# Transformer attention layer with normalisation, rotary embedding and low-rank adapter output

A Trainium2 kernel in raw Bass for eight cores, and a series of changes to it. Each change is traced through the code, then its result is given.

Five engine programs run side by side and are ordered only by semaphores: GpSimd loads activations and weights, SyncE moves tiles to and from DRAM scratch, and TensorE, VectorE and ScalarE compute. The first phase takes eight token groups through a ring of twelve `xr` slots, and TensorE forms keys and values in eight passes per group while VectorE centres, takes statistics and rotates. The attention phase runs 576 steps: TensorE issues `scores`, filler matmuls for the next head's queries or, in the last head, for the adapter, `av` and `rows`, ScalarE exponentiates into four `pbuf` slots, and VectorE masks, adds pairs in `quad` and normalises each tile. The last phase accumulates the output in eight PSUM banks, `obank`, and VectorE adds residual and bias before the store.

## The inputs

The reference program's inputs, by name, type and shape, before any split over the cores:

~~~text
L0_attn_x: float32 [2, 4096, 4096]
L0_attn_w_qkv: float32 [6144, 4096]
L0_attn_w_o: float32 [4096, 4096]
L0_ffn_gate: float32 [8, 16]
L0_ffn_kernel: float32 [4096, 4096]
L0_ffn_bias: float32 [4096]
L0_ffn_lora_A: float32 [16, 32, 4096]
L0_ffn_lora_B: float32 [16, 4096, 32]
L0_ffn_lora_A_shared: float32 [32, 4096]
L0_ffn_lora_B_shared: float32 [4096, 32]
~~~

## The kernel

This version passes the check below. Parts that the changes do not touch are left out, as marked.

~~~python
import numpy as np
import ml_dtypes
import concourse.bass as bass
import concourse.mybir as mybir
from contextlib import ExitStack
from concourse.bass_utils import run_bass_kernel_spmd
F32 = mybir.dt.float32
BF16 = mybir.dt.bfloat16
AF = mybir.ActivationFunctionType
ALU = mybir.AluOpType
bfdt = ml_dtypes.bfloat16
D = 4096
S = 4096
NH = 32
KVH = 8
HD = 128
CH = 512
TOWN = 1024
RANK = 32
NLORA = 16
NRTOT = NLORA * RANK
SHIFT = 12.0
SCALE = float(1.0 / np.sqrt(128.0))
EPS = 1e-5
NG = 8
NPASS = 8 * NG
RING = 12
NT = 8
STEPS = 72
NS = KVH * STEPS
KB = 1024
STEP = []
TILE_FIRST = []
TILE_LAST = []
for _i in range(NT):
# ... lines 36 to 38 left out
    TILE_LAST.append(len(STEP) - 1)
def last_step(tile):
    return (tile // NT) * STEPS + TILE_LAST[tile % NT]
def masks_upto(s):
    h, r = s // STEPS, s % STEPS
    return 2 * NT * h + sum(1 for x in STEP[:r + 1] if x[2] >= 0)
def build_program():
    nc = bass.Bass("TRN2", target_bir_lowering=False)
    dram = nc.dram_tensor
    def inp(name, shape, dt=F32):
        return dram(name, shape, dt, kind="ExternalInput").ap()
# ... lines 50 to 74 left out
    sc_v = dram("sc_v", [KVH, 128, 32, HD], BF16, kind="Internal").ap()
    sc_a = dram("sc_a", [KVH, 128, NT, CH], BF16, kind="Internal").ap()
    stack = ExitStack()
    def sem(name):
        return stack.enter_context(nc.semaphore(name))
    def sems(name, n):
        return [sem(f"{name}{i}") for i in range(n)]
    base = 16512
    def at(name, off, shape, dt):
        return nc.alloc_sbuf_tensor_at(name, [128] + shape, dt, offset=base + off)
    RA, RB, RC, RD = 0, 64 * KB, 128 * KB, 176 * KB
# ... lines 86 to 89 left out
    vbuf = [at(f"vb{i}", RB + 16 * KB * i + 8 * KB, [32, HD], BF16) for i in range(2)]
    qbuf = [at(f"qb{i}", RB + 32 * KB + 8 * KB * i, [NT, 4, 128], BF16) for i in range(2)]
    pbuf = at("pb", RB + 48 * KB, [4, 2, CH], BF16)
    prs = at("prs", RB + 56 * KB, [2, CH], BF16)
    pq = [at(f"pq{i}", RB + 58 * KB + KB * i, [CH], BF16) for i in range(2)]
    attnT = at("attnT", RB, [KVH, NT, 4, 128], BF16)
    xr = [at(f"xr{i}", RC + 4 * KB * i, [4, CH], BF16) for i in range(RING)]
    sq = [at(f"sq{i}", RC + 4 * KB * (8 + i), [4, CH], BF16) for i in range(4)]
    wqb = [at(f"wqb{i}", RC + 8 * KB * i, [32, 128], BF16) for i in range(6)]
# ... lines 99 to 118 left out
    sel = at("sel_s", RD + 29 * KB + 1280, [32], F32)
    stat = at("stat", RD + 29 * KB + 1408, [32, 2], F32)
    rtok = at("rtok", RD + 29 * KB + 1664, [32], F32)
    bnst = at("bnst", RD + 29 * KB + 1792, [8, 6], F32)
    lnv = at("lnv", RD + 29 * KB + 1984, [4], F32)
    cst = at("cst_s", RD + 29 * KB + 2016, [2], F32)
    csq = at("csq", RD, [2, TOWN], BF16)
    rinv = [at(f"rinv{i}", RD + 4 * KB + 2 * KB * i, [CH], F32) for i in range(2)]
    qeo = [at(f"qeo{i}", RD + 10 * KB + 2 * KB * i, [2, CH], BF16) for i in range(2)]
    aout = [at(f"aout{i}", RD + 14 * KB + KB * i, [CH], BF16) for i in range(2)]
# ... lines 129 to 137 left out
    pt = [nc.alloc_psum_tensor(f"pt{i}", [128, 2, CH], F32) for i in range(4)]
    p_sc = [pt[0], pt[1]]
    p_av = [pt[2][:, 0, :], pt[2][:, 1, :]]
    p_rs = pt[3][:, 0, :]
    p_q = pt[3][:, 1, :]
    obank = [pt[3][:, 1, :], pt[0][:, 0, :], pt[0][:, 1, :], pt[1][:, 0, :],
             pt[1][:, 1, :], pt[2][:, 0, :], pt[3][:, 0, :], pt[2][:, 1, :]]
    c_ld = sem("c_ld")
    x_ld = sems("x_ld", RING)
    wk_ld = sems("wk_ld", 8)
    wv_ld = sems("wv_ld", 8)
    cs_ld = sem("cs_ld")
    xt_ld = sems("xt_ld", 4)
    k_st, v_st = sems("k_st", 2), sems("v_st", 2)
    s_sum0, s_xc, s_sq, s_sqmm, s_var0 = (sem("sum0_ready"), sem("x_centred"), sem("squares_ready"),
                                          sem("squares_summed"), sem("var0_summed"))
    s_r0, s_col0, s_rt0 = sem("rstd0_ready"), sem("columns0_ready"), sem("columns0_copied")
    s_xfree, s_pass, s_ev = sem("x_chunk_free"), sem("pass_summed"), sem("pass_evicted")
    s_eofree, s_rope, s_crs = sem("eo_free"), sem("k_roped"), sem("cos_scaled")
    s_bn, s_var, s_rt = sem("stats_taken"), sem("var_ready"), sem("rstd_ready")
    s_dm, s_mb, s_dr, s_rb = sem("mean_diag"), sem("mean_spread"), sem("rstd_diag"), sem("rstd_spread")
    s_dgo, s_ob, s_oc = sem("own_diag"), sem("own_spread"), sem("own_copied")
    xo_ld = sems("xo_ld", 8)
    s_xn = sem("xn_ready")
    v_step = sem("ve_step")
    wq_ld = sems("wq_ld", 6)
    csq_ld, mask_ld, gm_ld = sem("csq_ld"), sem("mask_ld"), sem("gm_ld")
    kv_ld = sems("kv_ld", 2)
    s_qmm, s_qev, s_qrope = sem("q_summed"), sem("q_evicted"), sem("q_roped")
    q_sh = [[sems(f"q_sh{b}{t}_", 2) for t in range(2)] for b in range(2)]
    s_sc, s_exp, s_mask, s_av = sem("scores_ready"), sem("exp_ready"), sem("mask_done"), sem("av_added")
    s_quad, s_rw, s_rcp = sem("quad_ready"), sem("rows_summed"), sem("rows_copied")
    s_rinv, s_norm = sem("rinv_ready"), sem("attn_normed")
    a_st = sems("a_st", 2)
    aall_ld, as_ld = sem("aall_ld"), sem("as_ld")
    s_axz = sem("ax_zeroed")
    at_ld = sems("at_ld", KVH)
    w_ld = sems("w_ld", 6)
    s_wfree = sem("w_piece_free")
    ball_ld, bs_ld, bias_ld = sems("ball_ld", 2), sems("bs_ld", 2), sems("bias_ld", 2)
    s_bmm, s_bev = sem("beff_summed"), sem("beff_evicted")
    res_ld, o_st = sems("res_ld", 4), sems("o_st", 4)
    s_o, s_oev, s_out = sem("out_summed"), sem("out_evicted"), sem("out_ready")
    NLG = 10
    NQG = 8 * KVH
    def q_group_end(j):
        if j < NQG:
            return (j // 8 - 1) * STEPS + 9 * (j % 8) + 7
        k = j - NQG
        if k < 8:
            return (KVH - 1) * STEPS + 3 * k + 1
        return (KVH - 1) * STEPS + 24 + 9 * (k - 8) + 7
    def gpsimd_prog(g):
        def chunk_free(n):
            if n % 8 < 7:
                g.wait_ge(s_xfree, 7 * (n // 8) + n % 8 + 1)
            else:
                g.wait_ge(s_pass, 8 * (n // 8 + 1))
        def load_x(n):
            grp, c = n // 8, n % 8
            if 8 <= n < RING:
                g.wait_ge(s_var0, 1)
            if n >= RING:
                chunk_free(n - RING)
            g.dma_start(out=xr[n % RING][:], in_=i_xg[grp, c]).then_inc(x_ld[n % RING], 16)
        for n in range(8):
            load_x(n)
        for k in range(4):
            for z in range(2):
                g.dma_start(out=wk[:, k, 16 * z:16 * z + 16, :], in_=i_wk[k, :, 16 * z:16 * z + 16, :]
                            ).then_inc(wk_ld[2 * k + z], 16)
            if k == 0:
                g.dma_start(out=kcs[:], in_=i_cs[0]).then_inc(cs_ld, 16)
        for k in range(8):
            g.dma_start(out=wv[:, 4 * k:4 * k + 4, :], in_=i_wv[k]).then_inc(wv_ld[k], 16)
        for n in range(8, 8 * NG):
            if n % 8 == 4:
                grp = n // 8
                g.wait_ge(s_crs, grp)
                g.dma_start(out=kcs[:], in_=i_cs[grp]).then_inc(cs_ld, 16)
            load_x(n)
        for k in range(8):
            g.wait_ge(s_pass, 8 * (NG - 1) + k // 2 + 1)
            g.dma_start(out=xn[:, 4 * k:4 * k + 4, :], in_=i_xo[k]).then_inc(xo_ld[k], 16)
        def load_wq(w):
            slot = (w + 2) % 6
            if w < 6:
                chunk_free({0: 55, 1: 55, 2: 59, 3: 59, 4: 63, 5: 63}[w])
            else:
                o = w - 6
                g.wait_ge(s_qmm, 8 * (o // 4) + 4 + o % 4 + 1)
            g.dma_start(out=wqb[slot][:], in_=i_wq[w]).then_inc(wq_ld[slot], 16)
# ... lines 230 to 243 left out
        def load_b(oc):
            z = oc % 2
            if oc == 0:
                g.wait_ge(s_qrope, 4 * KVH)
            elif oc == 1:
                g.wait_ge(s_norm, NT * KVH)
            else:
                g.wait_ge(s_bmm, oc - 1)
                g.wait_ge(s_o, 8 * (oc - 1))
            g.dma_start(out=ball[z][:], in_=i_ball[oc]).then_inc(ball_ld[z], 16)
            for t in range(2):
                g.dma_start(out=b96[z][64:96, t, :], in_=i_bs[:, oc * CH:(oc + 1) * CH]).then_inc(bs_ld[z], 16)
        load_b(0)
        for w in range(64):
# ... lines 258 to 262 left out
            if w >= 6:
                g.wait_ge(s_wfree, w - 5)
            src = i_kern[oc, pc] if pc < 4 else i_wo[oc, pc - 4]
            g.dma_start(out=wr[w % 6][:], in_=src).then_inc(w_ld[w % 6], 16)
            if pc == 6 and oc + 1 < 8:
                load_b(oc + 1)
    def sync_prog(s):
        for dst, src in ((ident, i_ident), (onesf, i_onesf), (onesb, i_onesb), (sel, i_sel), (cst, i_cst)):
            s.dma_start(out=dst[:], in_=src).then_inc(c_ld, 16)
        def load_tok(n):
            tile, pc = 4 + n // 8, n % 8
            if n >= 4:
                s.wait_ge(s_bn, n - 3)
            s.dma_start(out=xtok[n % 4][:], in_=i_xtok[tile * 128:(tile + 1) * 128, pc * CH:(pc + 1) * CH]
                        ).then_inc(xt_ld[n % 4], 16)
        def store_k(grp, q):
            idx = 4 * grp + q
            s.wait_ge(s_rope, idx + 1)
            s.dma_start(out=sc_k[q].rearrange("h p t -> p h t")[:, :, grp * CH:(grp + 1) * CH],
                        in_=kout[idx % 2][:]).then_inc(k_st[idx % 2], 16)
        def store_v(tile):
            s.wait_ge(s_ev, 8 * (tile // 4) + 4 + tile % 4 + 1)
            s.dma_start(out=sc_v.rearrange("k p t d -> p k t d")[:, :, tile, :],
                        in_=vout[tile % 2][:]).then_inc(v_st[tile % 2], 16)
        s.wait_ge(wk_ld[5], 16)
        for grp in range(NG):
            if grp + 1 < NG:
                n0 = 32 * grp
                for k in range(32):
                    load_tok(n0 + k)
                    if k in (9, 15, 21, 27):
                        store_k(grp, (k - 9) // 6)
            else:
                for q in range(4):
                    store_k(grp, q)
            for t in range(4):
                store_v(4 * grp + t)
        def load_kv(h):
            z = h % 2
            if h >= 2:
                s.wait_ge(s_av, STEPS * (h - 1))
            for half in range(2):
                s.dma_start(out=kbuf[z][64 * half:64 * half + 64, :],
                            in_=sc_k[h // 2, half, 64 * (h % 2):64 * (h % 2) + 64, :]).then_inc(kv_ld[z], 16)
            s.dma_start(out=vbuf[z][:], in_=sc_v[h]).then_inc(kv_ld[z], 16)
        def shuffle(pi):
            h, t, pr = pi // 4, (pi // 2) % 2, pi % 2
            z = h % 2
            s.wait_ge(s_qrope, pi + 1)
            if h >= 2:
                s.wait_ge(s_sc, STEPS * (h - 1))
            for hd in range(2):
                for half in range(2):
                    s.dma_start(out=qbuf[z][64 * half:64 * half + 64, 4 * t:4 * t + 4, 2 * pr + hd, :],
                                in_=qeo[pi % 2][64 * hd:64 * hd + 64, half, :].rearrange("p (a m) -> p a m", a=4)
                                ).then_inc(q_sh[z][t][pr], 16)
        def store_a(tile):
            s.wait_ge(s_norm, tile + 1)
            s.dma_start(out=sc_a[tile // NT, :, tile % NT, :], in_=aout[tile % 2][:]).then_inc(a_st[tile % 2], 16)
        def load_at(k):
            s.wait_ge(a_st[0], 16 * 4 * (k + 1))
            s.wait_ge(a_st[1], 16 * 4 * (k + 1))
            s.dma_start(out=attnT[:, k, :, :, :], in_=sc_a[k].rearrange("p i (a m) -> p i a m", a=4)
                        ).then_inc(at_ld[k], 16)
# ... lines 327 to 335 left out
        for st in range(NS + 6):
# ... lines 337 to 345 left out
            if st == (KVH - 1) * STEPS + 8:
                s.wait_ge(s_av, STEPS * (KVH - 1))
                for k in (0, 1, 4):
                    load_at(k)
        s.wait_ge(s_av, NS)
        s.wait_ge(s_rw, NS // 2)
        for k in (2, 3, 5, 6, 7):
            load_at(k)
        def load_res(r):
            oc, tile = r // 8, r % 8
            if r >= 4:
                s.wait_ge(o_st[r % 4], 16 * (r // 4))
            s.dma_start(out=res[r % 4][:], in_=i_xres[tile * 128:(tile + 1) * 128, oc * CH:(oc + 1) * CH]
                        ).then_inc(res_ld[r % 4], 16)
        def load_bias(oc):
            if oc >= 2:
                s.wait_ge(s_out, 8 * (oc - 1))
            s.dma_start(out=bias[oc % 2][:], in_=i_bias[:, oc * CH:(oc + 1) * CH]).then_inc(bias_ld[oc % 2], 16)
        s.wait_ge(s_norm, NT * KVH)
        for z in range(2):
            for t in range(2):
# ... lines 367 to 372 left out
        for r in range(64):
# ... lines 374 to 377 left out
            s.dma_start(out=o_out[tile * 128:(tile + 1) * 128, oc * CH:(oc + 1) * CH],
                        in_=res[r % 4][:]).then_inc(o_st[r % 4], 16)
            if tile == 7 and oc + 2 < 8:
                load_bias(oc + 2)
        for z in range(4):
            s.wait_ge(o_st[z], 16 * 16)
    def tensor_prog(t):
        t.wait_ge(c_ld, 80)
        for c in range(8):
            t.wait_ge(x_ld[c], 16)
            for a in range(4):
                mm = t.matmul(pt[3][:, 0, :], onesb[:], xr[c][:, a, :], start=(c == 0 and a == 0),
                              stop=(c == 7 and a == 3))
        mm.then_inc(s_sum0, 1)
        for c in range(8):
            t.wait_ge(s_sq, c + 1)
            for a in range(4):
                mm = t.matmul(pt[3][:, 1, :], onesb[:], sq[c % 4][:, a, :], start=(c == 0 and a == 0),
                              stop=(c == 7 and a == 3))
            if c < 7:
                mm.then_inc(s_sqmm, 1)
            else:
                mm.then_inc(s_var0, 1)
        def spread_mean(grp):
            t.wait_ge(s_dm, grp)
            t.matmul(pt[3][:, 0, :], onesf[:], diag[:], start=True, stop=True).then_inc(s_mb, 1)
        def spread_rstd(grp):
            t.wait_ge(s_dr, grp)
            t.matmul(pt[3][:, 1, :], onesf[:], diag[:], start=True, stop=True).then_inc(s_rb, 1)
        for grp in range(NG):
            for q in range(8):
                ps = 8 * grp + q
                bank = pt[ps % 3]
                if q == 7 and grp + 1 < NG:
                    spread_mean(grp + 1)
                if grp == 0 and q == 2:
                    t.wait_ge(s_r0, 2)
                    for k in range(4):
# ... lines 416 to 419 left out
                    mm.then_inc(s_col0, 1)
                if grp == NG - 1 and q in (1, 2):
                    t.wait_ge(s_dgo, 2 * q)
                    if q == 2:
# ... lines 424 to 428 left out
                for dc in range(32):
                    n = 8 * grp + dc // 4
                    x = xr[n % RING]
                    if q == 0 and dc % 4 == 0:
                        t.wait_ge(s_xc, n + 1)
                    if q < 4:
                        if grp == 0 and dc % 16 == 0:
                            t.wait_ge(wk_ld[2 * q + dc // 16], 16)
                        for half in range(2):
                            mm = t.matmul(bank[:, half, :], wk[:, q, dc, half * 128:(half + 1) * 128], x[:, dc % 4, :],
                                          start=(dc == 0), stop=(dc == 31))
                    else:
                        if grp == 0 and q == 4 and dc % 4 == 0:
                            t.wait_ge(wv_ld[dc // 4], 16)
                        tile = q - 4
                        for half in range(2):
                            mm = t.matmul(bank[:, half, :], x[:, dc % 4, tile * 128:(tile + 1) * 128],
                                          wv[:, dc, half * CH:(half + 1) * CH], start=(dc == 0), stop=(dc == 31))
                            if q == 7 and dc % 4 == 3 and dc < 31 and half == 1:
                                mm.then_inc(s_xfree, 1)
                mm.then_inc(s_pass, 1)
            if grp + 1 < NG:
                spread_rstd(grp + 1)
        def q_mm(j, bank, dcs):
            h, half, b = j // 8, (j // 4) % 2, j % 4
            w = 4 * h + b
            slot = (w + 2) % 6
            if dcs[0] == 0 and half == 0:
                t.wait_ge(wq_ld[slot], 16 * (w // 6 + 1))
            for dc in dcs:
                if j == 0 and dc % 4 == 0:
                    t.wait_ge(s_xn, dc // 4 + 1)
                mm = t.matmul(bank, wqb[slot][:, dc, :], xn[:, dc, half * CH:(half + 1) * CH],
                              start=(dc == 0), stop=(dc == 31))
            if dcs[-1] == 31:
                mm.then_inc(s_qmm, 1)
        for j in range(8):
            if j >= 2:
                t.wait_ge(s_qev, j - 1)
            q_mm(j, p_q if j % 2 == 0 else p_rs, range(32))
        def scores(s):
            h, r = s // STEPS, s % STEPS
            i, p, dg = STEP[r]
            z = h % 2
            if r == 0:
                t.wait_ge(kv_ld[z], 48 * (h // 2 + 1))
            if p == 0 and i % 4 == 0:
                for pr in range(2):
                    t.wait_ge(q_sh[z][i // 4][pr], 64 * (h // 2 + 1))
            if s >= 2:
                t.wait_ge(s_exp, s - 1)
            else:
                t.wait_ge(s_ev, NPASS)
            for k in range(2):
                kt = 2 * p + k
                mm = t.matmul(p_sc[s % 2][:, k, :], kbuf[z][:, kt * 128:(kt + 1) * 128], qbuf[z][:, i, :, :],
                              start=True, stop=True)
            mm.then_inc(s_sc, 1)
        def a_mm(k, half):
            if k == 0 and half == 0:
                t.wait_ge(aall_ld, 16)
                t.wait_ge(gm_ld, 16)
            for c in range(2 * half, 2 * half + 2):
                dc = 4 * k + c
                for ch in range(4):
                    mm = t.matmul(p_q[:, c * 128:(c + 1) * 128], aall[:, ch, dc * 128:(dc + 1) * 128], gm[:, ch, :],
                                  start=(ch == 0), stop=(ch == 3))
            if half == 1:
                mm.then_inc(s_qmm, 1)
        def ax_mm(half, dcs):
            if dcs[0] == 0:
                t.wait_ge(as_ld, 32)
            for dc in dcs:
                mm = t.matmul(p_q[0:96, :], a96[:, dc, half, :], xn[:, dc, half * CH:(half + 1) * CH],
                              start=(dc == 0), stop=(dc == 31))
            if dcs[-1] == 31:
                mm.then_inc(s_qmm, 1)
        def fillers(s):
            h, r = s // STEPS, s % STEPS
            if h < KVH - 1:
                pos = r % 9
                if pos == 8:
                    return
                j = 8 * (h + 1) + r // 9
                if pos == 0:
                    t.wait_ge(s_qev, j)
                q_mm(j, p_q, range(4 * pos, 4 * pos + 4))
            elif r < 24:
                k, pos = r // 3, r % 3
                if pos == 2:
                    return
                if pos == 0:
                    t.wait_ge(s_qev, NQG + k)
                a_mm(k, pos)
            elif r < 42:
                half, pos = (r - 24) // 9, (r - 24) % 9
                if pos == 8:
                    return
                if pos == 0:
                    t.wait_ge(s_qev, NQG + 8 + half)
                ax_mm(half, range(4 * pos, 4 * pos + 4))
        def av(s):
            h, r = s // STEPS, s % STEPS
            i, p, dg = STEP[r]
            tile = NT * h + i
            if dg >= 0:
                t.wait_ge(s_mask, masks_upto(s))
            else:
                t.wait_ge(s_exp, s + 1)
            if p == 0 and tile >= 2:
                t.wait_ge(s_norm, tile - 1)
            for k in range(2):
                kt = 2 * p + k
                mm = t.matmul(p_av[tile % 2], vbuf[h % 2][:, kt, :], pbuf[:, s % 4, k, :],
                              start=(p == 0 and k == 0), stop=(p == 2 * i + 1 and k == 1))
            mm.then_inc(s_av, 1)
        def rows(qd):
            s = 2 * qd
            h, r = s // STEPS, s % STEPS
            i, p, _ = STEP[r]
            tile = NT * h + i
            t.wait_ge(s_quad, qd + 1)
            if p == 0 and tile >= 1:
                t.wait_ge(s_rcp, tile)
            t.matmul(p_rs, onesb[:], pq[qd % 2][:], start=(p == 0), stop=(p == 2 * i)).then_inc(s_rw, 1)
        t.wait_ge(s_qev, 8)
        scores(0)
        for s in range(NS):
            if s + 1 < NS:
                scores(s + 1)
            fillers(s)
            if s > 0:
                av(s - 1)
            if s % 2 == 0 and s > 0:
                rows(s // 2 - 1)
        av(NS - 1)
        rows(NS // 2 - 1)
        def beff(oc):
            t.wait_ge(ball_ld[oc % 2], 16 * (oc // 2 + 1))
            if oc > 0:
                t.wait_ge(s_oev, 8 * oc)
            else:
                t.wait_ge(s_norm, NT * KVH)
            for ch in range(4):
                mm = t.matmul(obank[7], gm[:, ch, :], ball[oc % 2][:, ch, :], start=(ch == 0), stop=(ch == 3))
            mm.then_inc(s_bmm, 1)
        for oc in range(8):
            for pc in range(8):
                w = 8 * oc + pc
                t.wait_ge(w_ld[w % 6], 16 * (w // 6 + 1))
                for tile in range(8):
                    if pc == 0:
                        if tile == 4:
                            beff(oc)
                        if tile == 7:
                            t.wait_ge(s_bev, oc + 1)
                        elif oc > 0:
                            t.wait_ge(s_oev, 8 * (oc - 1) + tile + 1)
                        elif tile == 0:
                            t.wait_ge(s_qev, NQG + NLG)
                        elif tile == 1:
                            t.wait_ge(s_exp, NS)
                        elif tile == 5:
                            t.wait_ge(s_norm, NT * KVH - 1)
                        elif tile == 6:
                            t.wait_ge(s_rcp, NT * KVH)
                    for k in range(8):
                        dc = 8 * pc + k
                        if pc < 4:
                            lhs = xn[:, dc, tile * 128:(tile + 1) * 128]
                        else:
                            hd = dc - 32
                            if oc == 0 and tile == 0 and hd % 4 == 0:
                                t.wait_ge(at_ld[hd // 4], 16)
                            lhs = attnT[:, hd // 4, tile, hd % 4, :]
                        mm = t.matmul(obank[tile], lhs, wr[w % 6][:, k, :], start=(dc == 0), stop=False)
                    if pc < 7:
                        if tile == 7:
                            mm.then_inc(s_wfree, 1)
                    else:
                        if tile == 7:
                            mm.then_inc(s_wfree, 1)
                        if tile == 0:
                            t.wait_ge(bs_ld[oc % 2], 32 * (oc // 2 + 1))
# ... lines 613 to 615 left out
    def vector_prog(v):
        done = [0]
        def step(op):
            op.then_inc(v_step, 1)
            done[0] += 1
        def own():
            v.wait_ge(v_step, done[0])
        v.wait_ge(c_ld, 80)
        def centre(n):
            x = xr[n % RING]
            v.wait_ge(x_ld[n % RING], 16 * (n // RING + 1))
            v.tensor_tensor(x[:], x[:], m_bc[:].unsqueeze(1).to_broadcast([128, 4, CH]), ALU.subtract
                            ).then_inc(s_xc, 1)
        def scale_cos(grp):
            v.wait_ge(cs_ld, 16 * (grp + 1))
            if grp == 0:
                v.wait_ge(s_r0, 2)
                r = r_bc0[:]
            else:
                v.wait_ge(s_rb, grp)
                r = pt[3][:, 1, :]
            if grp > 0:
                v.wait_ge(s_rope, 4 * grp)
            v.tensor_tensor(crs[:], kcs[:], r.unsqueeze(1).to_broadcast([128, 2, CH]), ALU.mult).then_inc(s_crs, 1)
        def rope(cos, sin, dst, dst_free, eo_free, ready):
            step(v.tensor_tensor(tt1[:], eo[:], cos.unsqueeze(1).to_broadcast([128, 2, CH]), ALU.mult))
            v.tensor_tensor(tt2[:], eo[:], sin.unsqueeze(1).to_broadcast([128, 2, CH]), ALU.mult
                            ).then_inc(eo_free[0], 1)
            v.wait_ge(eo_free[0], eo_free[1])
            own()
            if dst_free is not None:
                v.wait_ge(dst_free[0], dst_free[1])
            step(v.tensor_tensor(dst[:, 0, :], tt1[:, 0, :], tt2[:, 1, :], ALU.subtract))
            own()
            v.tensor_tensor(dst[:, 1, :], tt1[:, 1, :], tt2[:, 0, :], ALU.add).then_inc(ready[0], 1)
            v.wait_ge(ready[0], ready[1])
        def rope_k(grp, q):
            idx = 4 * grp + q
            v.wait_ge(s_ev, 8 * grp + q + 1)
            v.wait_ge(s_crs, grp + 1)
            rope(crs[:, 0, :], crs[:, 1, :], kout[idx % 2],
                 (k_st[idx % 2], 16 * (idx // 2)) if idx >= 2 else None, (s_eofree, idx + 1), (s_rope, idx + 1))
        def stats(n):
            tile, pc = 4 + n // 8, n % 8
            v.wait_ge(xt_ld[n % 4], 16 * (n // 4 + 1))
            if pc == 0 and n > 0:
                own()
            v.bn_stats(bnst[:, pc, :], xtok[n % 4][:]).then_inc(s_bn, 1)
            if pc == 7:
                v.wait_ge(s_bn, n + 1)
                if n % 32 < 31:
                    step(v.bn_aggr(stat[:, tile, :], bnst[:]))
                else:
                    v.bn_aggr(stat[:, tile, :], bnst[:]).then_inc(s_var, 1)
                    v.wait_ge(s_var, n // 32 + 1)
                    own()
        def mean_of(t0, n, width):
            return stat[:, t0:t0 + n, 0:1].to_broadcast([128, n, width])
        def rstd_of(t0, n, width):
            return rtok[:, t0:t0 + n].unsqueeze(2).to_broadcast([128, n, width])
        v.wait_ge(s_sum0, 1)
        step(v.tensor_scalar(m_bc[:], pt[3][:, 0, :], 1.0 / D, None, ALU.mult))
        own()
        for n in range(8):
            centre(n)
        for grp in range(NG):
            if grp > 0:
                for n in range(8 * grp + 4, 8 * grp + 8):
                    centre(n)
            scale_cos(grp)
            if grp == NG - 1:
                for z in range(2):
                    v.tensor_tensor(dgo[z][:], sel[:].unsqueeze(1).to_broadcast([128, 16, 32]),
                                    mean_of(16 * z, 16, 32), ALU.mult).then_inc(s_dgo, 1)
            for q in range(4):
# ... lines 691 to 693 left out
                rope_k(grp, q)
                if grp == 0 and q == 2:
                    v.wait_ge(s_col0, 1)
                    step(v.tensor_copy(stat[:, 0:4, 0], pt[3][:, 0, 0:4]))
                    v.tensor_copy(rtok[:, 0:4], pt[3][:, 1, 0:4]).then_inc(s_rt0, 1)
                if grp == NG - 1:
                    if q == 0:
# ... lines 701 to 703 left out
                        for z in range(2):
                            v.tensor_tensor(dgo[z][:], sel[:].unsqueeze(1).to_broadcast([128, 16, 32]),
                                            rstd_of(16 * z, 16, 32), ALU.mult).then_inc(s_dgo, 1)
                    else:
                        if q == 1:
                            v.wait_ge(s_ob, 4)
# ... lines 710 to 712 left out
                        for k in (2 * q - 2, 2 * q - 1):
                            normalise(v, step, own, k)
            if grp + 1 < NG:
                for k in range(24, 32):
# ... lines 717 to 720 left out
                v.wait_ge(s_mb, grp + 1)
                step(v.tensor_copy(m_bc[:], pt[3][:, 0, :]))
                v.wait_ge(s_rt, grp + 1)
                v.tensor_tensor(diag[:], ident[:].unsqueeze(1).to_broadcast([128, 4, 128]), rstd_of(t0, 4, 128),
# ... lines 725 to 728 left out
        for k in (6, 7):
            normalise(v, step, own, k)
        v.wait_ge(csq_ld, 16)
        def rope_q(pi):
            h, half, pr = pi // 4, (pi // 2) % 2, pi % 2
            v.wait_ge(s_qev, 2 * pi + 2)
            free = None
            if pi >= 2:
                o = pi - 2
                free = (q_sh[(o // 4) % 2][(o // 2) % 2][o % 2], 64 * (o // 8 + 1))
            rope(csq[:, 0, half * CH:(half + 1) * CH], csq[:, 1, half * CH:(half + 1) * CH], qeo[pi % 2],
                 free, (s_eofree, 4 * NG + pi + 1), (s_qrope, pi + 1))
# ... lines 741 to 745 left out
        def mask(s):
            i, p, dg = STEP[s % STEPS]
            v.wait_ge(s_exp, s + 1)
            pb = pbuf[:, s % 4, :, :].rearrange("p k (a m) -> p k a m", a=4)
            v.tensor_tensor(pb, pb, dmask[:, 2 * dg:2 * dg + 2, :].unsqueeze(2).to_broadcast([128, 2, 4, 128]),
                            ALU.mult).then_inc(s_mask, 1)
        def quad(qd):
            s = 2 * qd
            v.wait_ge(s_exp, s + 2)
            if STEP[s % STEPS][2] >= 0:
                v.wait_ge(s_mask, masks_upto(s + 1))
            own()
            step(v.tensor_tensor(prs[:], pbuf[:, s % 4, :, :], pbuf[:, s % 4 + 1, :, :], ALU.add))
            own()
            if qd >= 2:
                v.wait_ge(s_rw, qd - 1)
            v.tensor_tensor(pq[qd % 2][:], prs[:, 0, :], prs[:, 1, :], ALU.add).then_inc(s_quad, 1)
            v.wait_ge(s_quad, qd + 1)
        def normalise_attn(tile):
            ls = last_step(tile)
            v.wait_ge(s_rcp, tile + 1)
            v.wait_ge(s_av, ls + 1)
            v.reciprocal(rinv[tile % 2][:], rinv[tile % 2][:]).then_inc(s_rinv, 1)
            v.wait_ge(s_rinv, tile + 1)
            if tile >= 2:
                v.wait_ge(a_st[tile % 2], 16 * (tile // 2))
            v.tensor_tensor(aout[tile % 2][:], p_av[tile % 2], rinv[tile % 2][:], ALU.mult).then_inc(s_norm, 1)
        for s in range(NS):
            if STEP[s % STEPS][2] >= 0:
                mask(s)
            for tile in range(NT * KVH):
                if tile % NT == 0 and s == last_step(tile) + 3:
                    normalise_attn(tile)
            if s % 2 == 1:
                quad(s // 2)
            for tile in range(NT * KVH):
                if tile % NT != 0 and s == last_step(tile) + 2:
                    normalise_attn(tile)
            for pi in range(4, 4 * KVH):
                if s == q_group_end(2 * pi + 1) + 2:
                    rope_q(pi)
            if s == (KVH - 1) * STEPS + 12:
                v.memset(ax96[:], 0.0).then_inc(s_axz, 1)
        normalise_attn(NT * KVH - 1)
        for r in range(64):
            oc, tile = r // 8, r % 8
            v.wait_ge(s_o, r + 1)
            v.wait_ge(res_ld[r % 4], 16 * (r // 4 + 1))
            v.tensor_tensor(res[r % 4][:], obank[tile], res[r % 4][:], ALU.add).then_inc(s_oev, 1)
            if tile == 0:
                v.wait_ge(bias_ld[oc % 2], 16 * (oc // 2 + 1))
            v.wait_ge(s_oev, r + 1)
            v.tensor_tensor(res[r % 4][:], res[r % 4][:], bias[oc % 2][:], ALU.add).then_inc(s_out, 1)
    def normalise(v, step, own, k):
        x = xn[:, 4 * k:4 * k + 4, :]
        v.wait_ge(xo_ld[k], 16)
        step(v.tensor_tensor(x, x, own_m[:].unsqueeze(1).to_broadcast([128, 4, TOWN]), ALU.subtract))
        own()
        v.tensor_tensor(x, x, own_r[:].unsqueeze(1).to_broadcast([128, 4, TOWN]), ALU.mult).then_inc(s_xn, 1)
    def scalar_prog(a):
# ... lines 806 to 816 left out
        for grp in range(NG):
            for q in range(8):
                ps = 8 * grp + q
                a.wait_ge(s_pass, ps + 1)
                if q < 4:
                    idx = 4 * grp + q
                    if idx > 0:
                        a.wait_ge(s_eofree, idx)
                    a.copy(eo[:], pt[ps % 3][:]).then_inc(s_ev, 1)
                else:
                    tile = 4 * grp + q - 4
                    if tile >= 2:
                        a.wait_ge(v_st[tile % 2], 16 * (tile // 2))
                    if q == 4:
                        if grp == 0:
                            a.wait_ge(s_rt0, 1)
                        else:
                            a.wait_ge(s_rt, grp)
                    a.activation(vout[tile % 2][:].rearrange("p k d -> p (k d)"),
                                 pt[ps % 3][:].rearrange("p a n -> p (a n)"), AF.Copy,
                                 scale=rtok[:, tile:tile + 1]).then_inc(s_ev, 1)
                if q == 5 and grp + 1 < NG:
                    t0 = 4 * (grp + 1)
                    a.wait_ge(s_var, grp + 1)
                    a.activation(lnv[:], stat[:, t0:t0 + 4, 1], AF.Ln, bias=EPS).then_inc(s_lnv, 1)
                    a.wait_ge(s_lnv, grp + 1)
                    a.activation(rtok[:, t0:t0 + 4], lnv[:], AF.Exp, scale=-0.5).then_inc(s_rt, 1)
        def evict_q(j):
            pi, half = j // 2, j % 2
            a.wait_ge(s_qmm, j + 1)
            if half == 0:
                a.wait_ge(s_eofree, 4 * NG + pi)
            bank = p_rs if j < 8 and j % 2 == 1 else p_q
            a.copy(eo[:, half, :], bank).then_inc(s_qev, 1)
        for j in range(8):
            evict_q(j)
        def evict_a(k):
            a.wait_ge(s_qmm, NQG + k + 1)
            a.copy(a96[:, 4 * k:4 * k + 4, :, 0:64],
                   p_q.rearrange("p (c t l) -> p c t l", c=4, t=2)).then_inc(s_qev, 1)
        def evict_ax(half):
            a.wait_ge(s_qmm, NQG + 8 + half + 1)
            if half == 0:
                a.wait_ge(s_axz, 1)
            c0 = half * CH
            a.copy(ax96[0:32, c0:c0 + 256], p_q[0:32, 0:256])
            a.copy(ax96[32:64, c0 + 256:c0 + CH], p_q[32:64, 256:CH])
            a.copy(ax96[64:96, c0:c0 + CH], p_q[64:96, :]).then_inc(s_qev, 1)
        def copy_rows(tile):
            a.wait_ge(s_rw, last_step(tile) // 2 + 1)
            if tile >= 2:
                a.wait_ge(s_norm, tile - 1)
            a.copy(rinv[tile % 2][:], p_rs).then_inc(s_rcp, 1)
        for s in range(NS):
            a.wait_ge(s_sc, s + 1)
            if s >= 4:
                a.wait_ge(s_av, s - 3)
                a.wait_ge(s_quad, (s - 4) // 2 + 1)
            a.activation(pbuf[:, s % 4, :, :], p_sc[s % 2][:], AF.Exp, scale=SCALE, bias=-SHIFT).then_inc(s_exp, 1)
            for j in range(8, NQG):
                if s == q_group_end(j) + 1:
                    evict_q(j)
            for k in range(NLG):
                if s == q_group_end(NQG + k) + 1:
                    if k < 8:
                        evict_a(k)
                    else:
                        evict_ax(k - 8)
            for tile in range(NT * KVH):
                if s == last_step(tile) + 2:
                    copy_rows(tile)
        copy_rows(NT * KVH - 1)
        for oc in range(8):
            a.wait_ge(s_bmm, oc + 1)
            if oc >= 2:
                a.wait_ge(s_o, 8 * (oc - 1))
            a.copy(b96[oc % 2][0:64, 0, :], obank[7][0:64, :])
            a.copy(b96[oc % 2][0:64, 1, :], obank[7][64:128, :]).then_inc(s_bev, 1)
    s_lnv = sem("ln_ready")
    with nc.Block() as block:
        @block.gpsimd
        def _(g):
            gpsimd_prog(g)
        @block.sync
        def _(s):
            sync_prog(s)
        @block.tensor
        def _(t):
            tensor_prog(t)
        @block.vector
        def _(v):
            vector_prog(v)
        @block.scalar
        def _(s):
            scalar_prog(s)
    stack.close()
    return nc
def _rope_tables():
    inv = 1.0 / (500000.0 ** (np.arange(0, HD, 2, dtype=np.float64) / HD))
    t = np.arange(S, dtype=np.float64)
    ang = np.outer(inv, t)
    cos = np.cos(ang).astype(np.float32)
    sin = np.sin(ang).astype(np.float32)
    cos2 = np.concatenate([cos, cos], 0)
    sin2 = np.concatenate([sin, sin], 0)
    return cos2, sin2
def _half_perm(nheads):
    perm = []
    for p in range(nheads // 2):
        for half in range(2):
            for h in (2 * p, 2 * p + 1):
                base = h * HD + half * 64
                perm.extend(range(base, base + 64))
    return np.asarray(perm)
_NC_CACHE = {}
def prepare_in_maps(L0_attn_x, L0_attn_w_qkv, L0_attn_w_o, L0_ffn_gate,
# ... lines 933 to 979 left out
    for c in range(8):
        b, j = c // 4, c % 4
        xg, gm = per_batch[b]
        owntok = (512 * np.arange(NT)[:, None] + 4 * np.arange(128)[None, :] + j).reshape(-1)
        xres = cont(x[b][owntok])
        xo = cont(xres.T.reshape(8, 4, 128, TOWN).transpose(0, 2, 1, 3))
# ... lines 986 to 999 left out
def kernel(**inputs):
    in_maps, slices = prepare_in_maps(**inputs)
    if "nc" not in _NC_CACHE:
        _NC_CACHE["nc"] = build_program()
    nc = _NC_CACHE["nc"]
    res = run_bass_kernel_spmd(nc, in_maps, core_ids=list(range(8)))
    out = np.empty((2, S, D), dtype=np.float32)
    for c in range(8):
        b, owntok = slices[c]
        out[b, owntok, :] = res.results[c]["out"]
    return out.reshape(2, S, D)
~~~

## The check

Each version is built for the chip and then run in the instruction-level simulator with its race detector on. The run must end, and the outputs must be finite and agree with the reference within bounds. A version can fail by a data race (a PSUM bank conflict among them), a semaphore race, a deadlock, NaN or inf, wrong values, a read of memory that it has not written, or a refusal by the build. The simulator fills memory that was never written with NaN and refuses most reads of bytes that still belong to an earlier tile.

## Change 1, to the kernel above

~~~diff
--- before.py
+++ after.py
@@ -166,8 +166,7 @@
     s_qmm, s_qev, s_qrope = sem("q_summed"), sem("q_evicted"), sem("q_roped")
     q_sh = [[sems(f"q_sh{b}{t}_", 2) for t in range(2)] for b in range(2)]
     s_sc, s_exp, s_mask, s_av = sem("scores_ready"), sem("exp_ready"), sem("mask_done"), sem("av_added")
-    s_quad, s_rw, s_rcp = sem("quad_ready"), sem("rows_summed"), sem("rows_copied")
-    s_rinv, s_norm = sem("rinv_ready"), sem("attn_normed")
+    s_quad, s_rw, s_rinv, s_norm = sem("quad_ready"), sem("rows_summed"), sem("rinv_ready"), sem("attn_normed")
     a_st = sems("a_st", 2)
     aall_ld, as_ld = sem("aall_ld"), sem("as_ld")
     s_axz = sem("ax_zeroed")
@@ -549,7 +548,7 @@
             tile = NT * h + i
             t.wait_ge(s_quad, qd + 1)
             if p == 0 and tile >= 1:
-                t.wait_ge(s_rcp, tile)
+                t.wait_ge(s_rinv, tile)
             t.matmul(p_rs, onesb[:], pq[qd % 2][:], start=(p == 0), stop=(p == 2 * i)).then_inc(s_rw, 1)
         t.wait_ge(s_qev, 8)
         scores(0)
@@ -557,11 +556,9 @@
             if s + 1 < NS:
                 scores(s + 1)
             fillers(s)
-            if s > 0:
-                av(s - 1)
+            av(s)
             if s % 2 == 0 and s > 0:
                 rows(s // 2 - 1)
-        av(NS - 1)
         rows(NS // 2 - 1)
         def beff(oc):
             t.wait_ge(ball_ld[oc % 2], 16 * (oc // 2 + 1))
@@ -591,7 +588,7 @@
                         elif tile == 5:
                             t.wait_ge(s_norm, NT * KVH - 1)
                         elif tile == 6:
-                            t.wait_ge(s_rcp, NT * KVH)
+                            t.wait_ge(s_rinv, NT * KVH)
                     for k in range(8):
                         dc = 8 * pc + k
                         if pc < 4:
@@ -763,9 +760,10 @@
             v.wait_ge(s_quad, qd + 1)
         def normalise_attn(tile):
             ls = last_step(tile)
-            v.wait_ge(s_rcp, tile + 1)
-            v.wait_ge(s_av, ls + 1)
-            v.reciprocal(rinv[tile % 2][:], rinv[tile % 2][:]).then_inc(s_rinv, 1)
+            v.wait_ge(s_rw, ls // 2 + 1)
+            if tile >= 2:
+                v.wait_ge(s_norm, tile - 1)
+            v.reciprocal(rinv[tile % 2][:], p_rs).then_inc(s_rinv, 1)
             v.wait_ge(s_rinv, tile + 1)
             if tile >= 2:
                 v.wait_ge(a_st[tile % 2], 16 * (tile // 2))
@@ -774,12 +772,13 @@
             if STEP[s % STEPS][2] >= 0:
                 mask(s)
             for tile in range(NT * KVH):
-                if tile % NT == 0 and s == last_step(tile) + 3:
+                early = 2 if tile % NT == NT - 1 else 3
+                if tile % NT in (0, NT - 1) and s == last_step(tile) + early:
                     normalise_attn(tile)
             if s % 2 == 1:
                 quad(s // 2)
             for tile in range(NT * KVH):
-                if tile % NT != 0 and s == last_step(tile) + 2:
+                if tile % NT not in (0, NT - 1) and s == last_step(tile) + 2:
                     normalise_attn(tile)
             for pi in range(4, 4 * KVH):
                 if s == q_group_end(2 * pi + 1) + 2:
@@ -862,11 +861,6 @@
             a.copy(ax96[0:32, c0:c0 + 256], p_q[0:32, 0:256])
             a.copy(ax96[32:64, c0 + 256:c0 + CH], p_q[32:64, 256:CH])
             a.copy(ax96[64:96, c0:c0 + CH], p_q[64:96, :]).then_inc(s_qev, 1)
-        def copy_rows(tile):
-            a.wait_ge(s_rw, last_step(tile) // 2 + 1)
-            if tile >= 2:
-                a.wait_ge(s_norm, tile - 1)
-            a.copy(rinv[tile % 2][:], p_rs).then_inc(s_rcp, 1)
         for s in range(NS):
             a.wait_ge(s_sc, s + 1)
             if s >= 4:
@@ -882,10 +876,6 @@
                         evict_a(k)
                     else:
                         evict_ax(k - 8)
-            for tile in range(NT * KVH):
-                if s == last_step(tile) + 2:
-                    copy_rows(tile)
-        copy_rows(NT * KVH - 1)
         for oc in range(8):
             a.wait_ge(s_bmm, oc + 1)
             if oc >= 2:
~~~

The change removes `copy_rows` and `s_rcp`, has `normalise_attn` take the reciprocal straight from `p_rs` without waiting on `s_av`, and issues `av(s)` one step earlier. Two things are to be checked: whether `s_rw` at `ls // 2 + 1` implies that every `av` matmul of that tile has completed, and whether the waits of `av`, `rows` and `normalise_attn` can all be met at every tile boundary.

Tile i runs p = 0 to 2i + 1, so its last step `ls` is odd, and `rows(ls // 2)` raises `s_rw` to `ls // 2 + 1`. TensorE issues that matmul at loop step ls + 1, or behind the loop for the last tile, and `av(ls)` stands ahead of it in both cases. The Trainium skill's TensorE page says that matmuls complete in program order, so the sums in `p_av` are complete when the wait passes.

VectorE at step v needs `scores(v)` from TensorE step v - 1, `quad` needs `rows` from step v - 3, and `normalise_attn`, at ls + 2 or ls + 3, needs `rows` from step ls + 1. TensorE at step t needs `mask(t)`. At a tile's first step f, `av` needs `s_norm` at `tile - 1`, which VectorE raises by step f - 1. At f + 2, `rows` needs `s_rinv` at `tile`, raised at VectorE step f + 1 or f + 2 from TensorE work up to step f + 1. No wait points forward, and from tile 1 on `p_rs` is restarted only behind the reciprocal that reads it.

Verdict: it passes the check.

Result: the version passed the check.

## Change 2, on top of change 1

~~~diff
--- before.py
+++ after.py
@@ -197,7 +197,7 @@
             if 8 <= n < RING:
                 g.wait_ge(s_var0, 1)
             if n >= RING:
-                chunk_free(n - RING)
+                g.wait_ge(s_xfree, n - RING + 1)
             g.dma_start(out=xr[n % RING][:], in_=i_xg[grp, c]).then_inc(x_ld[n % RING], 16)
         for n in range(8):
             load_x(n)
~~~

The change replaces `chunk_free(n - RING)` in `load_x` with a wait for `s_xfree` to reach `n - RING + 1`. Two things are to be checked: whether that count implies that the last matmul reading the old chunk in `xr[n % RING]` has completed, and whether `s_xfree` can reach that count for every `n` before TensorE needs chunk `n` itself.

TensorE raises `s_xfree` seven times per group, in the pass `q == 7` behind the last reads of chunks 0 to 6. For chunk m = n - RING with m % 8 < 7 the old count was 7(m // 8) + m % 8 + 1; the new one is m + 1, never smaller. For m % 8 == 7 the new count is 8(m // 8) + 8, which lies at or beyond the first increment of the following group. Matmuls complete in program order, so the old chunk has been read in every case.

The counter falls one behind the chunks with every group. Groups 0 to 4 give 5 x 7 = 35. `load_x(47)` awaits 47 - 12 + 1 = 36, and the 36th increment belongs to group 5, pass `q == 7`, `dc` 3.

Chunk 47 is the last of group 5, chunks 40 to 47. In pass `q == 0`, at `dc` 28, TensorE awaits `s_xc` at 48. That needs `centre(47)`, which awaits `x_ld[11]` at 64. Slot 11 has had chunks 11, 23 and 35, giving 48, and the fourth load is `load_x(47)` itself. GpSimd waits for TensorE, TensorE for VectorE, VectorE for GpSimd.

Verdict: it deadlocks.

Result: the version deadlocked.

~~~text
DeadlockException: Deadlock detected!
simulate(): machine quiescent with 5 timeline(s) still parked — deadlock:
  Core 0: PL waits for PE, PE waits for DVE, DVE waits for PL.
  Core 0: PL is stuck at I-252 (EventSemaphore, just before kernel.py:201): x_chunk_free (Sem146) is 35 and must be >= 36. PE I-5012 (Matmult, kernel.py:444) would add 1, but comes 409 instructions after I-4603, where PE is stuck; 20 more instructions would add to it.
  Core 0: PE is stuck at I-4603 (EventSemaphore, just before kernel.py:437): x_centred (Sem139) is 47 and must be >= 48. DVE I-17809 (TensorTensor, kernel.py:624) would add 1, but comes 1 instruction after I-17808, where DVE is stuck; 16 more instructions would add to it.
[cut]
~~~

## Change 3, to the kernel above

~~~diff
--- before.py
+++ after.py
@@ -549,7 +549,7 @@
             tile = NT * h + i
             t.wait_ge(s_quad, qd + 1)
             if p == 0 and tile >= 1:
-                t.wait_ge(s_rcp, tile)
+                t.wait_ge(s_rinv, tile)
             t.matmul(p_rs, onesb[:], pq[qd % 2][:], start=(p == 0), stop=(p == 2 * i)).then_inc(s_rw, 1)
         t.wait_ge(s_qev, 8)
         scores(0)
~~~

The change makes the first `rows` matmul of each tile wait on `s_rinv` instead of `s_rcp`. Two things are to be checked: whether `s_rinv` at `tile` implies that `copy_rows` has finished reading the previous tile's sums from `p_rs`, and whether `normalise_attn` can reach its reciprocal without needing anything that TensorE issues after the waiting `rows`.

`normalise_attn(tile - 1)` waits for `s_rcp` at `tile` before its `v.reciprocal`, and that instruction raises `s_rinv` to `tile`. `copy_rows(tile - 1)` raises `s_rcp` to `tile` when its copy from `p_rs` completes. So `s_rinv` at `tile` follows the read of the previous sums, and the matmul that restarts `p_rs` overwrites nothing still wanted.

Let f be the tile's even first step. The waiting `rows(f // 2)` stands at TensorE loop step f + 2, behind `scores(f + 3)` and `av(f + 1)`. The reciprocal of the previous tile stands at VectorE step f + 1, or at f + 2 when that tile has i = 0. It needs `s_av` at f, from `av(f - 1)` at TensorE step f, and `copy_rows`, which needs `rows(f // 2 - 1)` from the same step.

Ahead of it on VectorE, `quad(f // 2)` needs `scores(f + 1)` from step f and `rows` from step f - 2. `mask(f + 2)`, in the i = 0 case, needs `scores(f + 2)` from step f + 1. All of this is issued before the waiting matmul, so the wait is met.

Verdict: it passes the check.

Result: the version passed the check.

## Change 4, on top of change 1

~~~diff
--- before.py
+++ after.py
@@ -446,6 +446,8 @@
                             if q == 7 and dc % 4 == 3 and dc < 31 and half == 1:
                                 mm.then_inc(s_xfree, 1)
                 mm.then_inc(s_pass, 1)
+                if q == 7:
+                    t.sem_inc(s_xfree, 1)
             if grp + 1 < NG:
                 spread_rstd(grp + 1)
         def q_mm(j, bank, dcs):
~~~

The change adds a `t.sem_inc(s_xfree, 1)` on TensorE after the pass with `q == 7` of each group. Two things are to be checked: whether the count `7 * (n // 8) + n % 8 + 1` awaited in `chunk_free` still implies that chunk `n` in `xr` has been read, and whether the added increment is ordered after the completion of the matmuls issued before it.

In the pass `q == 7`, `mm.then_inc(s_xfree, 1)` fires at `dc` 3, 7, up to 27, seven times per group, and `chunk_free` counts seven per group. The added increment makes it eight. After group 0 the semaphore stands at 8, and `chunk_free(8)` awaits 7 + 0 + 1 = 8, although chunk 8 in `xr[8]` is read until the last pass of group 1. `load_x(20)` may then overwrite it, so the count has lost its meaning. That load comes later, behind `g.wait_ge(s_crs, 2)`, which needs `spread_rstd(1)`, issued after the added increment of group 0.

The first break is in group 0 itself. `t.sem_inc` runs on the sequencer, and the Trainium skill's PSUM page says that the sequencer waits only for earlier instructions to be dispatched. After the `dc` 3 matmul that carries the first increment, 56 matmuls follow in the pass, with no wait among them. Nothing orders the added increment behind that matmul's completion.

GpSimd's wait in `load_x(12)`, `chunk_free(0)`, is for 1, and either increment can satisfy it. The load into `xr[0]` may start before chunk 0 has been read.

Verdict: it fails with a semaphore race.

Result: the version failed with a semaphore race.

~~~text
SemaphoreRace: PE (I-2409) increments semaphore 146:x_chunk_free from 7 to 8 and is not ordered after Pool (I-174)'s wait for it >= 1, which can be met by PE (I-2352) (incremented it to 1) and also by this update: on hardware the wait may pass after either.
~~~
